# A change to a kernel

A Trainium2 kernel in raw Bass. Each change is traced through the code before it is run; then its result is given, and at the end why.

## The inputs

From the reference program:

~~~python
kernel_name = 'mk_conv_preact_d2_conv_nchw512_r4_bf2af3'
~~~

The reference program's inputs, by name, type and shape:

~~~text
x: float32 [8, 128, 16, 16]
L0_conv_sin: float32 [256, 16]
L0_conv_cos: float32 [256, 16]
L0_conv_w_qkvo: float32 [512, 128]
L0_conv_b_qkvo: float32 [512]
L0_conv_w_lepe: float32 [128, 1, 5, 5]
L0_conv_b_lepe: float32 [128]
L0_conv_w_proj: float32 [128, 128]
L0_conv_b_proj: float32 [128]
L1_conv_norm_w: float32 [128]
L1_conv_norm_b: float32 [128]
L1_conv_W_in: float32 [128, 32]
L1_conv_conv_w: float32 [64, 1, 4]
L1_conv_conv_b: float32 [64]
L1_conv_W_x: float32 [34, 64]
L1_conv_W_dt: float32 [64, 2]
L1_conv_b_dt: float32 [64]
L1_conv_A_log: float32 [64, 16]
L1_conv_D: float32 [64]
L1_conv_W_out: float32 [32, 64]
L1_conv_proj_w: float32 [128, 128]
L1_conv_proj_b: float32 [128]
L1_conv_skip_scale: float32 [1]
~~~

## The kernel

This version passes the check below. Parts that the changes do not touch are left out, as marked.

~~~python
from contextlib import ExitStack
import concourse.bass as bass
from concourse import mybir
F32 = mybir.dt.float32
BF16 = mybir.dt.bfloat16
ALU = mybir.AluOpType
ACT = mybir.ActivationFunctionType
AX_X = mybir.AxisListType.X
P = 128
B, C, H, W = 8, 128, 16, 16
T = H * W
HEADS, HD = 8, 16
Q, CM = 4, 32
DI, DS, DCONV, DTR = 64, 16, 4, 2
GROUPS, SG, DD = 8, 4, 32
# ... lines 16 to 19 left out
ROUNDS = len(PLACES)
# ... lines 21 to 36 left out
def block_kernel(nc, x, w0, w1, cc, out):
    with ExitStack() as ctx:
        def sb(name, shape, dt=F32):
            return ctx.enter_context(nc.sbuf_tensor(name, shape, dt))
        sems = {}
        def S(name):
            if name not in sems:
                sems[name] = ctx.enter_context(nc.semaphore(name))
            return sems[name]
        X = sb("X", [P, B, T])
# ... lines 47 to 50 left out
        wpatch = sb("wpatch", [P, Q * ROUNDS, CM])
        wtap, wtaps = sb("wtap", [P, DI]), sb("wtaps", [P, DCONV, DI])
        wdt = sb("wdt", [P, P])
        negA0, negA = sb("negA0", [P, GROUPS]), sb("negA", [P, GROUPS])
# ... lines 55 to 69 stand in the diff
        x1sq, gi, ga, nv, lnv, rs, ms = (sb(n, [P, w]) for n, w in (
            ("x1sq", T), ("gi", 2), ("ga", 2), ("nv", 1), ("lnv", 1), ("rs", 1), ("ms", 1)))
        xg, sq, lr, rr, xl = (sb(n, [P, T]) for n in ("xg", "sq", "lr", "rr", "xl"))
        XN = [sb(f"XN_{j}", [P, DCONV - 1 + T]) for j in range(2)]
        XN4 = sb("XN4", [P, Q, T])
        xk = [sb(f"xk_{j}", [P, T]) for j in range(2)]
        xs = [sb(f"xs_{j}", [P, 2, T]) for j in range(2)]
        zs = [sb(f"zs_{j}", [P, 2, T]) for j in range(2)]
# ... lines 78 to 82 left out
        Bs, Cs = ([sb(f"{n}_{k}", [P, 4 * T]) for k in range(SG)] for n in ("Bs", "Cs"))
        dec = [sb(f"dec_{j}", [P, 4, T]) for j in range(4)]
        hst = [sb(f"hst_{j}", [P, 4 * T]) for j in range(4)]
        y2 = sb("y2", [P, 2, T])
        sq2, lr2, rr2, xl2 = (sb(n, [P, T]) for n in ("sq2", "lr2", "rr2", "xl2"))
        F0, F1, F2, Y = (ctx.enter_context(nc.psum_tensor(n, [P, 512], F32)) for n in ("F0", "F1", "F2", "Y"))
        DB = ctx.enter_context(nc.psum_tensor("DB", [P, 4, 2 * T], F32))
        DU, BIN = DB[:, 0:2, :], DB[:, 2:4, :]
        def flat(ap):
            return ap.rearrange("p a t -> p (a t)")
        def wt(name, i=0, n=None, rows=P):
            for tile, table in ((W0s, W0), (W1s, W1), (CCs, CC)):
                if name in table:
                    a, w = table[name]
                    n = w if n is None else n
                    return tile[0:rows, a + i:a + i + n]
# ... lines 99 to 104 stand in the diff
        def segment(works, s):
            for work in works:
                while work[1] == s:
                    work[1] = work[2] + next(work[0], IDLE) * work[3] // 8
        def periods(eng, chains, start, unit, finish):
            weights, front, lepe, mid, tail, back, lead = chains
# ... lines 111 to 136 left out
            for left in (2, 1, 0):
                period(B - 1 - left, (B - 1 - left) % 2, ahead=left)
            finish()
            run([begin(back, B - 1, 1)], 0, SEGMENTS)
# ... lines 141 to 149 stand in the diff
        delta_dram = nc.dram_tensor("delta_scratch", [2, DI, 2, 2 * T], F32).ap()
        bc_dram = nc.dram_tensor("bc_scratch", [2, 2, DS, 2 * 2 * T], F32).ap()
# ... lines 152 to 155 left out
        def _(sp):
            sp.dma_start(X[:, 0:1, :], x_dram[:, 0:1, :]).then_inc(S("x0_loaded"), 16)
# ... lines 158 to 161 left out
            sp.dma_start(X[:, 1:, :], x_dram[:, 1:, :]).then_inc(S("x_loaded"), 16)
# ... lines 163 to 192 left out
            def load_bc(b, j, k):
# ... lines 194 to 197 left out
                for which, (copies, sem) in enumerate(((Bs[k], "b_copied"), (Cs[k], "c_copied"))):
                    rows = bc_dram[j, which, SG * k:SG * k + SG]
                    sp.dma_start(copies[:], rows.unsqueeze(0).broadcast_to([DD, SG, 4 * T])).then_inc(
                        S(f"{sem}_{k}"), 16)
            def load_delta(b, j, kg):
# ... lines 203 to 205 left out
                sp.dma_start(flat(dlt[2 * j + kg][:]), rows.unsqueeze(1).broadcast_to([DD, SG, 4 * T])).then_inc(
                    S(f"delta_copied_{kg}"), 16)
            def tail(b, j):
# ... lines 209 to 212 left out
                spill(b, j)
                yield 19
# ... lines 215 to 225 stand in the diff
                sp.wait_ge(S("delta_out"), 16 * 2)
                load_delta(b, j, 1)
                load_bc(b, j, 3)
            def back(b, j):
                yield 31
                sp.wait_ge(S("f2_read"), b + 2)
                sp.dma_start(out_dram[:, bass.ds(b, 1), :], X[:, bass.ds(b, 1), :]).then_inc(S("stored"), 16)
# ... lines 233 to 244 left out
            sp.wait_ge(S("stored"), 16 * B)
        @block.tensor
        def _(pe):
            mm = nc.tensor.matmul
            def setup():
                pe.wait_ge(S("group_loaded"), 16)
                averages(0, 0, 1, F0)
                pe.wait_ge(S("cc_loaded"), 16)
                pe.wait_ge(S("wqkvo_loaded"), 16)
            def averages(k, lo, hi, bank):
                pe.wait_ge(S("gin_ready"), k + 1)
# ... lines 256 to 264 stand in the diff
                mm(F2[:, 0:P], wt("wdt_in", rows=DTR), wt("wdt_out", rows=DTR), start=True, stop=True)
                mm(F2[:, P:P + 1], wt("pw"), wt("lnb"), start=True, stop=True)
                for kg in range(2):
                    last = mm(F2[:, T + P * kg:T + P * kg + P], wt("wout", P * kg, P), wt("center"),
                              start=True, stop=True)
                last.then_inc(S("wprod_done"), 1)
            def front(b, j):
                yield 1
                pe.wait_ge(S("xg0_ready"), b + 1)
                wait(pe, "kvm_ready", b)
                for i in range(2):
# ... lines 276 to 302 stand in the diff
                yield 28
                pe.wait_ge(S("kvT_ready"), b + 1)
                for blk in range(2):
                    last = mm(F0[:, 0:P], KVT[:, blk, :], KVT[:, 2 + blk, :], start=(blk == 0), stop=(blk == 1))
                last.then_inc(S("kv_done"), 1)
            def lepe(b, j):
                for n, (dy, dx) in enumerate(PLACES):
                    yield (24, 25, 26, 26, 28, 29, 29, 29)[n]
                    if n == 0:
                        pe.wait_ge(S("wpatch_ready"), 1)
                        pe.wait_ge(S("v_shifted"), 16 * len(SHIFTS) * (b + 1))
                        wait(pe, "xl_ready", b)
                    at = dy * WP + dx
                    for q in range(Q):
                        img = V4[:, q, at:at + H * WP].rearrange("p (h w) -> p h w", h=H)
                        last = mm(F1[CM * q:CM * q + CM, 0:T], wpatch[:, ROUNDS * q + n, :],
                                  img[:, :, 0:W],
                                  start=(n == 0), stop=(n == ROUNDS - 1))
                last.then_inc(S("lepe_done"), 1)
# ... lines 322 to 335 stand in the diff
                yield 20
                pe.wait_ge(S("sq_ready"), b + 1)
                mm(F1[:, T:2 * T], wt("mean"), sq[:], start=True, stop=True).then_inc(S("var_done"), 1)
            def quarters(half):
                return XN4[:].rearrange("p (a h) t -> p a h t", h=2)[:, :, half, :]
            def tail(b, j):
                yield 3
                pe.wait_ge(S("xn_shifted"), 16 * DCONV * b)
                wait(pe, "bc_ready", b)
                if isinstance(b, int) and b == 1:
                    pe.wait_ge(S("decay_ready"), SG)
                wait(pe, "f2_read", max(1, b - 1) if isinstance(b, int) else b - 1)
                for half in range(2):
                    last = mm(F2[DI * half:DI * half + DI, :], wtap[:], quarters(half), start=True, stop=True)
                last.then_inc(S("xp_done"), 1)
                yield 6
                pe.wait_ge(S("xs_ready"), b + 1)
                for kg in range(2):
                    for i in range(Q):
                        half, qq = divmod(i, 2)
                        last = mm(F2[CM * i:CM * i + CM, T * kg:T * kg + T], wt("wz", CM * kg, CM),
                                  XN4[:, 2 * qq + half, :], start=True, stop=True)
                last.then_inc(S("z_done"), 1)
                yield 8
                pe.wait_ge(S("zs_ready"), b + 1)
                mm(F2[:], wdt[:], flat(xs[j][:]), start=True, stop=True).then_inc(S("dt_done"), 1)
                yield 11
# ... lines 363 to 369 stand in the diff
                    for q in range(Q):
                        qq, half = divmod(q, 2)
                        last = mm(DB[DI * half:DI * half + DI, q, 0:T], wtaps[CM * q:CM * q + CM, k, :],
                                  XN[j][CM * q:CM * q + CM, k:k + T], start=(k == 0), stop=(k == DCONV - 1))
                last.then_inc(S("xp_done"), 1)
                for kg in range(2):
                    for i in range(Q):
                        half, qq = divmod(i, 2)
                        rows = slice(CM * (2 * qq + half), CM * (2 * qq + half) + CM)
# ... lines 379 to 411 stand in the diff
                for half in range(2):
                    p0 = DI * half + DD * kg
# ... lines 414 to 424 stand in the diff
                        half, qq = divmod(i, 2)
# ... lines 426 to 431 stand in the diff
            def start():
                broadcast_du(0, 0, 0)
            def unit(b, j, g, side, more):
                side()
                if g == SG - 1:
# ... lines 437 to 439 left out
                side()
                side()
                if g >= LAG:
                    collect(b, j, g - LAG)
                elif not isinstance(b, int) or b > 0:
# ... lines 445 to 450 stand in the diff
            periods(pe, (weights, front, lepe, mid, tail, back, lead), start, unit, finish)
        @block.scalar
        def _(act):
# ... lines 454 to 456 left out
            act.dma_start(W0s[:, w0_split:], w0[:, w0_split:]).then_inc(S("w0_loaded"), 16)
# ... lines 458 to 465 left out
            def deviations(k, lo, hi):
                act.wait_ge(S("gnv_ready"), k + 1)
                af(gln[:, lo:hi, :], gnv[:, lo:hi, :], ACT.Ln, bias=wt("eps"), scale=-1.0).then_inc(S("gln_ready"), 1)
                act.wait_ge(S("gln_ready"), k + 1)
                af(grs[:, lo:hi, :], gln[:, lo:hi, :], ACT.Exp, scale=-0.5).then_inc(S("grs_ready"), 1)
            def front(b, j):
                yield 0
                act.wait_ge(S("gms_ready"), 1 if isinstance(b, int) and b == 0 else 2)
                af(xg0[:].unsqueeze(1), X[:, bass.ds(b, 1), :], ACT.Identity, bias=gms[:, bass.ds(b, 1), :],
                   scale=grs[:, bass.ds(b, 1), :]).then_inc(S("xg0_ready"), 1)
# ... lines 476 to 484 stand in the diff
                yield 9
                act.wait_ge(S("vo_done"), b + 1)
                wait(act, "lepe_done", b)
                af(vpad[:, 0:WP * WP].rearrange("p (h w) -> p h w", h=WP)[:, PAD:PAD + H, PAD:PAD + W],
                   F0[:, 0:T].rearrange("p (h w) -> p h w", h=H),
                   ACT.Identity, bias=wt("bqkvo", 2, 1)).then_inc(S("vpad_ready"), 1)
                yield 9
                af(vS[:], F0[:, 0:T], ACT.Identity, bias=wt("bqkvo", 2, 1))
                yield 9
                wait(act, "u3_ready", b - 1)
# ... lines 495 to 507 stand in the diff
                af(zS[j][:], lz[:], ACT.Exp, scale=-1.0).then_inc(S("zS_ready"), 1)
                yield 27
                act.wait_ge(S("kvT_done"), b + 1)
                nc.scalar.copy(flat(KVT[:]), F0[:]).then_inc(S("kvT_ready"), 1)
# ... lines 512 to 522 stand in the diff
                yield 18
                act.wait_ge(S("lnv_ready"), b + 1)
                af(rs[:], lnv[:], ACT.Exp, scale=-0.5).then_inc(S("rs_ready"), 1)
                yield 18
                act.wait_ge(S("gms_ready"), 2)
                act.wait_ge(S("ms_ready"), b + 1)
                af(xg[:].unsqueeze(1), X[:, bass.ds(b, 1), :], ACT.Identity, bias=ms[:], scale=rs[:]).then_inc(
# ... lines 530 to 532 left out
                af(sq[:], F1[:, 0:T], ACT.Square).then_inc(S("sq_ready"), 1)
                yield 20
                act.wait_ge(S("var_done"), b + 1)
                af(lr[:], F1[:, T:2 * T], ACT.Ln, bias=wt("eps")).then_inc(S("lr_ready"), 1)
# ... lines 537 to 544 left out
            def tail(b, j):
# ... lines 546 to 561 left out
                af(F2[:], ab[:], ACT.Exp, scale=-1.0).then_inc(S("em_ready"), 1)
                yield 8
                act.wait_ge(S("em_ready"), b + 1)
                wait(act, "cor_ready", b)
                af(um1[:], F2[:], ACT.Identity, bias=1.0)
                yield 8
                wait(act, "dl1_ready", b)
                af(lnu[:], F2[:], ACT.Ln, bias=1.0).then_inc(S("lnu_ready"), 1)
                yield 11
                act.wait_ge(S("bc_done"), b + 1)
                wait(act, "bc_out", 16 * b)
                nc.scalar.copy(bc[:], F2[0:2 * 2 * DS, :]).then_inc(S("bc_ready"), 1)
                yield 19
# ... lines 575 to 581 stand in the diff
                    rows = slice(DI * half, DI * half + DI)
                    last = af(xs[j][rows], DB[rows, half::2, 0:T], ACT.Silu, bias=wt("convb")[rows])
                last.then_inc(S("xs_ready"), 1)
# ... lines 585 to 591 stand in the diff
                af(um1[:], ab[:], ACT.Exp, scale=-1.0).then_inc(S("em_ready"), 1)
# ... lines 593 to 599 stand in the diff
                yield 25
                act.wait_ge(S("xc2_done"), b + 1)
                af(sq2[:], F2[:, 0:T], ACT.Square).then_inc(S("sq2_ready"), 1)
                yield 31
                act.wait_ge(S("var2_done"), b + 1)
                af(lr2[:], F2[:, T:2 * T], ACT.Ln, bias=wt("eps")).then_inc(S("lr2_ready"), 1)
# ... lines 606 to 611 stand in the diff
                    for half, bank in enumerate((Y, F2)):
                        last = af(dec[g][:, 2 * half:2 * half + 2, 1:T],
                                  bank[:].rearrange("p (a t) -> p a t", a=2)[:, :, 1:T], ACT.Exp,
                                  scale=negA[:, g:g + 1])
                    last.then_inc(S("decay_ready"), 1)
                    return
                wait(act, "h_ready", GROUPS * b + g - 3)
                if g % SG == 0:
                    act.wait_ge(S(f"delta_copied_{g // SG}"), 16 * (b + g // SG))
                af(dec[g % 4][:, :, 1:T], dlt[2 * j + g // SG][:, :, 1:T], ACT.Exp, scale=negA[:, g:g + 1]).then_inc(
# ... lines 622 to 626 left out
            def unit(b, j, g, side, more):
                side()
                side()
                if g + LEAD < GROUPS:
                    if not isinstance(b, int) or b > 0 or g + LEAD >= SG:
                        decay(b, j, g + LEAD)
                elif more:
                    decay(b + 1, 1 - j, g + LEAD - GROUPS)
# ... lines 635 to 643 stand in the diff
            setup()
            periods(act, (weights, front, lepe, mid, tail, back, lead), start, unit, lambda: None)
        @block.gpsimd
        def _(pool):
            tt = nc.gpsimd.tensor_tensor
# ... lines 649 to 651 left out
            for tile in dec:
                nc.gpsimd.memset(tile[:, :, 0:1], 0.0).then_inc(S("borders_zero"), 1)
            pool.wait_ge(S("w0_loaded"), 16)
# ... lines 655 to 666 stand in the diff
                yield 12
                pool.wait_ge(S("u2_ready"), b + 1)
                pool.wait_ge(S("o_ready"), b + 1)
                tt(u3[:], u2[:], oS[j][:], ALU.mult).then_inc(S("u3_ready"), 1)
            def tail(b, j):
                yield 13
                pool.wait_ge(S("cor_ready"), b + 1)
                tt(dl1[:], lnu[:], cor[:], ALU.subtract).then_inc(S("dl1_ready"), 1)
                yield 13
                pool.wait_ge(S("dl1_ready"), b + 1)
                wait(pool, "delta_out", 16 * 2 * b)
                tt(delta[:], dl1[:], rl[:], ALU.add).then_inc(S("delta_ready"), 1)
                pool.wait_ge(S("delta_ready"), b + 1)
                wait(pool, "du_bc", 2 * (b - 1))
                tt(du[j][:], delta[:], flat(xs[j][:]), ALU.mult).then_inc(S("du_ready"), 1)
            def lead(b, j):
                yield from ()
            def back(b, j):
                yield from ()
            def unit(b, j, g, side, more):
# ... lines 687 to 696 stand in the diff
                yield from ()
            periods(pool, (weights, front, lepe, mid, tail, back, lead), lambda: None, unit, lambda: None)
        @block.vector
        def _(dve):
# ... lines 701 to 721 left out
            def variances(k, lo, hi, bank):
# ... lines 723 to 727 left out
                v.tensor_tensor(gsq[:, lo:hi, :], averages, averages, ALU.mult).then_inc(S("gsq_ready"), 1)
# ... lines 729 to 731 left out
            def offsets(k, lo, hi):
                dve.wait_ge(S("grs_ready"), k + 1)
                v.scalar_tensor_tensor(out=gms[:, lo:hi, :], in0=gavg[:, lo:hi, 0:1], scalar=-1.0,
                                       in1=grs[:, lo:hi, :], op0=ALU.mult, op1=ALU.mult).then_inc(S("gms_ready"), 1)
            def weights(b, j):
                yield 0
                dve.wait_ge(S("w0_loaded"), 16)
                dve.wait_ge(S("w1_loaded"), 32)
# ... lines 740 to 772 stand in the diff
                v.tensor_reduce(nmx[:], F0[:, 0:T], AX_X, ALU.max, negate=True).then_inc(S("nmx_ready"), 1)
                yield 19
                dve.wait_ge(S("exp_eff"), b + 1)
                v.reciprocal(rE[:], sumE[:]).then_inc(S("rE_ready"), 1)
# ... lines 777 to 789 stand in the diff
                v.tensor_tensor(KVM[j][:], F0[:, 0:P], wt("head"), ALU.mult).then_inc(S("kvm_ready"), 1)
            def lepe(b, j):
                yield from ()
            def mid(b, j):
                yield 11
                dve.wait_ge(S("res_done"), b + 1)
                dve.wait_ge(S("zS_ready"), b + 1)
                v.tensor_tensor(u1[:], F1[:, T:2 * T], zS[j][:], ALU.mult).then_inc(S("u1_ready"), 1)
                yield 11
                dve.wait_ge(S("lepe_done"), b + 1)
# ... lines 800 to 813 stand in the diff
                                       op0=ALU.mult, op1=ALU.subtract).then_inc(S("nv_ready"), 1)
                yield 18
                dve.wait_ge(S("rs_ready"), b + 1)
                wait(dve, "xg_ready", b)
                v.scalar_tensor_tensor(out=ms[:], in0=ga[:, 0:1], scalar=-1.0, in1=rs[:],
                                       op0=ALU.mult, op1=ALU.mult).then_inc(S("ms_ready"), 1)
                yield 22
                dve.wait_ge(S("rr_ready"), b + 1)
                v.scalar_tensor_tensor(out=xl[:], in0=F1[:, 0:T], scalar=wt("lnw"), in1=rr[:],
                                       op0=ALU.mult, op1=ALU.mult).then_inc(S("xl_ready"), 1)
            def tail(b, j):
                yield 12
                dve.wait_ge(S("lnu_ready"), b + 1)
                wait(dve, "dl1_ready", b)
# ... lines 828 to 837 stand in the diff
                v.tensor_tensor(cor[:], dl1[:], um1[:], ALU.subtract).then_inc(S("cor_ready"), 1)
# ... lines 839 to 843 left out
                v.tensor_tensor(delta[:], dl1[:], rl[:], ALU.add).then_inc(S("delta_ready"), 1)
                dve.wait_ge(S("delta_ready"), b + 1)
                v.tensor_tensor(du[j][:], delta[:], flat(xs[j][:]), ALU.mult).then_inc(S("du_ready"), 1)
# ... lines 847 to 877 stand in the diff
            periods(dve, (weights, front, lepe, mid, tail, back, lead), lambda: None, unit, lambda: None)
def kernel(**inputs):
    import numpy as np
# ... lines 881 to 894 left out
    for n, (py, px) in enumerate(PLACES):
        for k, (y, x) in enumerate(PATCH):
            tap = (py + y, px + x)
            if tap not in placed and 0 <= min(tap) and max(tap) < KS:
                placed.add(tap)
                wlepe[k, :, :, n] = a["L0_conv_w_lepe"][:, 0, tap[0], tap[1]].reshape(Q, CM).T
    wlepe = wlepe.reshape(P, Q * ROUNDS)
    w0 = pack(W0, W0_COLS, {
# ... lines 903 to 909 stand in the diff
    wz[DCONV - 1] = W_in[DI:].T
    for kg in range(2):
        for q in range(Q):
            i = 2 * (q % 2) + q // 2
            wout[CM * q:CM * q + CM, kg, CM * i:CM * i + CM] = W_out[:, CM * kg:CM * kg + CM]
    wbc = np.zeros((2, DI, 2, 2 * DS), f)
    for half in range(2):
# ... lines 917 to 919 left out
    w1 = pack(W1, W1_COLS, {
# ... lines 921 to 923 left out
        "convt": np.tile(a["L1_conv_conv_w"][:, 0, :].T.reshape(1, DCONV * DI), (P, 1)),
        "wzr": np.tile(W_in[DI:].T, (Q, 1)), "convb": col(both(a["L1_conv_conv_b"])),
# ... lines 926 to 931 left out
    ident = np.eye(P, dtype=f)
    head = (c[:, None] // HD == c[None] // HD).astype(f)
    rot = np.zeros((P, P), f)
# ... lines 935 to 955 left out
~~~

## The check

Each version is built for the chip and then run in the instruction-level simulator with its race detector on. The run must end, and the outputs must be finite and agree with the reference within bounds. A version can fail by a data race, a semaphore race, a deadlock, NaN or inf, wrong values, a read of memory that it has not written, or a refusal by the build. The simulator fills memory that was never written with NaN and refuses most reads of bytes that still belong to an earlier tile.

## Change 1, to the kernel above

~~~diff
--- before.py
+++ after.py
@@ -55,15 +55,15 @@
         bout = sb("bout", [P, 1])
         cwout = sb("cwout", [P, 2, P])
         dsel = sb("dsel", [P, 4, CM])
-        xg0, e_qk, r_qk = sb("xg0", [P, T]), sb("e_qk", [P, 2, T]), sb("r_qk", [P, 2, T])
+        xg0, r_qk = sb("xg0", [P, T]), sb("r_qk", [P, 2, T])
         QK, kraw = sb("QK", [P, 2, T]), sb("kraw", [P, T])
-        qsum, Mq, nmx, Ex, sumE, rE, ksum, Mk = (sb(n, [P, w]) for n, w in (
-            ("qsum", 1), ("Mq", P), ("nmx", 1), ("Ex", T), ("sumE", 1), ("rE", 1), ("ksum", 1), ("Mk", P)))
+        qsum, Mq, nmx, sumE, rE, ksum, Mk = (sb(n, [P, w]) for n, w in (
+            ("qsum", 1), ("Mq", P), ("nmx", 1), ("sumE", 1), ("rE", 1), ("ksum", 1), ("Mk", P)))
         vS, oS = sb("vS", [P, T]), [sb(f"oS_{j}", [P, T]) for j in range(2)]
         vpad = sb("vpad", [P, WP * WP + SHIFTS[-1]])
         V4 = sb("V4", [P, Q, WP * WP])
-        t1, t2 = sb("t1", [P, 2, T]), sb("t2", [P, 2, T])
-        QKR = [sb(f"QKR_{j}", [P, 2, T]) for j in range(2)]
+        tq, tk = sb("tq", [P, 2, T]), sb("tk", [P, 2, T])
+        QR = [sb(f"QR_{j}", [P, T]) for j in range(2)]
         lz, zS = sb("lz", [P, T]), [sb(f"zS_{j}", [P, T]) for j in range(2)]
         KVT, KVM = sb("KVT", [P, 4, P]), [sb(f"KVM_{j}", [P, P]) for j in range(2)]
         u1, u2, u3 = sb("u1", [P, T]), sb("u2", [P, T]), sb("u3", [P, T])
@@ -99,6 +99,10 @@
         def wait(eng, name, count):
             if not isinstance(count, int) or count > 0:
                 eng.wait_ge(S(name), count)
+        def halved(b):
+            return isinstance(b, int) and b >= B - HALVED
+        def halves(tile, half):
+            return tile[:, 2 * T * half:2 * T * half + 2 * T]
         def begin(chain, b, j, at=0, rate=8):
             steps = chain(b, j)
             return [steps, at + next(steps, IDLE) * rate // 8, at, rate]
@@ -141,9 +145,10 @@
         SIDES = 4
         SEGMENTS = SIDES * GROUPS
         IDLE = 100 * SEGMENTS
-        PROLOGUE = (((113, 8),), ((59, 4),), ((48, 3), (81, 8), (116, 6)), ((0, 12), (43, 7), (72, 13), (98, 14)), ((15, 6), (39, 11), (85, 7), (112, 10)), ((35, 6),))
-        START = 110
+        PROLOGUE = (((110, 8),), ((64, 8),), ((44, 8), (80, 8), (108, 8)), ((20, 8), (55, 8), (80, 8), (108, 8)), ((17, 8), (44, 8), (81, 8), (108, 8)), ((30, 8),))
+        START = 108
         LAG = 1
+        HALVED = 2
         LEAD = 2
         v_dram = nc.dram_tensor("v_scratch", [P, WP * WP + SHIFTS[-1]], F32).ap()
         xn_dram = nc.dram_tensor("xn_scratch", [P, DCONV - 1 + T], F32).ap()
@@ -215,11 +220,11 @@
                 load_delta(b, j, 0)
                 load_delta(b, j, 1)
             def lead(b, j):
-                yield 1
+                yield 12
                 sp.wait_ge(S("bc_ready"), b + 1)
                 sp.dma_start(bc_dram[j].rearrange("w s (h n) -> h (w s) n", h=2), bc[:]).then_inc(S("bc_out"), 16)
                 load_bc(b, j, 0)
-                yield 15
+                yield 14
                 spill(b, j)
                 load_bc(b, j, 1)
                 load_bc(b, j, 2)
@@ -256,9 +261,9 @@
                 mm(bank[:, 0:2 * (hi - lo)], wt("group"), gin[:, lo:hi, :].rearrange("p b s -> p (b s)"),
                    start=True, stop=True).then_inc(S("gavg_done"), 1)
             def weights(b, j):
-                yield 5
+                yield 2
                 averages(1, 1, B, F2)
-                yield 6
+                yield 2
                 pe.wait_ge(S("gavg_ready"), 2)
                 pe.wait_ge(S("w0_loaded"), 16)
                 pe.wait_ge(S("w1_loaded"), 32)
@@ -276,27 +281,31 @@
                     last = mm(F0[:, T * i:T * i + T], wt("wqkvo", C * i, C), xg0[:], start=True, stop=True)
                 last.then_inc(S("qk_done"), 1)
                 yield 9
-                pe.wait_ge(S("qk_act"), 2 * b + 2)
+                pe.wait_ge(S("q_ready"), b + 1)
+                pe.wait_ge(S("k_ready"), b + 1)
                 for i in range(2):
                     last = mm(F0[:, T * i:T * i + T], wt("wqkvo", C * (2 + i), C), xg0[:], start=True, stop=True)
                 last.then_inc(S("vo_done"), 1)
                 yield 12
-                pe.wait_ge(S("k_ready"), b + 1)
                 pe.wait_ge(S("mq_ready"), b + 1)
                 pe.wait_ge(S("o_ready"), b + 1)
                 mm(F0[:, 0:T], Mq[:], kraw[:], start=True, stop=True).then_inc(S("eff_done"), 1)
-                yield 19
-                pe.wait_ge(S("kk_ready"), b + 1)
-                mm(F0[:], wt("rot"), flat(QK[:]), start=True, stop=True).then_inc(S("rot_done"), 1)
                 yield 22
                 pe.wait_ge(S("mk_ready"), b + 1)
-                pe.wait_ge(S("t2_ready"), b + 1)
                 mm(F0[:, 0:T], Mk[:], QK[:, 0, :], start=True, stop=True).then_inc(S("den_done"), 1)
-                yield 23
-                pe.wait_ge(S("rope_ready"), b + 1)
+                yield 22
+                pe.wait_ge(S("tq_ready"), b + 1)
+                for which, turn in enumerate(("ident", "rot")):
+                    last = mm(F0[:, T:2 * T], wt(turn), tq[:, which, :], start=(which == 0), stop=(which == 1))
+                last.then_inc(S("rope_done"), 1)
+                yield 24
                 pe.wait_ge(S("lz_ready"), b + 1)
+                pe.wait_ge(S("qr_ready"), b + 1)
+                pe.wait_ge(S("tk_ready"), b + 1)
                 for blk in range(2):
-                    nc.tensor.transpose(F0[:, P * blk:P * blk + P], QKR[j][:, 1, P * blk:P * blk + P], wt("ident"))
+                    for which, turn in enumerate(("ident", "rot")):
+                        mm(F0[:, P * blk:P * blk + P], tk[:, which, P * blk:P * blk + P], wt(turn),
+                           start=(which == 0), stop=(which == 1))
                     last = nc.tensor.transpose(F0[:, 2 * P + P * blk:3 * P + P * blk], vS[:, P * blk:P * blk + P],
                                                wt("ident"))
                 last.then_inc(S("kvT_done"), 1)
@@ -322,14 +331,19 @@
             def mid(b, j):
                 yield 9
                 pe.wait_ge(S("kvm_ready"), b + 1)
-                pe.wait_ge(S("rope_ready"), b + 1)
-                mm(F1[:, T:2 * T], KVM[j][:], QKR[j][:, 0, :], start=True, stop=True).then_inc(S("res_done"), 1)
+                pe.wait_ge(S("qr_ready"), b + 1)
+                mm(F1[:, T:2 * T], KVM[j][:], QR[j][:], start=True, stop=True).then_inc(S("res_done"), 1)
+                yield 12
+                pe.wait_ge(S("gms_ready"), 2)
+                pe.wait_ge(S("u2_ready"), b + 1)
+                mm(F1[:, T:2 * T], wt("ident"), X[:, bass.ds(b, 1), :].rearrange("p b t -> p (b t)"), start=True,
+                   stop=False)
                 yield 12
                 pe.wait_ge(S("u3_ready"), b + 1)
-                mm(F1[:, 0:T], wt("wproj"), u3[:], start=True, stop=True).then_inc(S("proj_done"), 1)
+                mm(F1[:, T:2 * T], wt("wproj"), u3[:], start=False, stop=True).then_inc(S("proj_done"), 1)
                 yield 17
                 pe.wait_ge(S("gi_ready"), b + 1)
-                mm(F1[:, T:T + 2], wt("groupsum"), gi[:], start=True, stop=True).then_inc(S("g2_done"), 1)
+                mm(F1[:, 0:2], wt("groupsum"), gi[:], start=True, stop=True).then_inc(S("g2_done"), 1)
                 yield 19
                 pe.wait_ge(S("xg_ready"), b + 1)
                 mm(F1[:, 0:T], wt("center"), xg[:], start=True, stop=True).then_inc(S("xc_done"), 1)
@@ -363,7 +377,7 @@
                 pe.wait_ge(S("cor_ready"), b + 1)
                 mm(F2[0:2 * 2 * DS, :], wt("wBC"), flat(xs[j][:]), start=True, stop=True).then_inc(S("bc_done"), 1)
             def lead(b, j):
-                yield 0
+                yield 3
                 pe.wait_ge(S("xn_ready"), b + 1)
                 pe.wait_ge(S("weights_ready"), 1)
                 for k in range(DCONV):
@@ -379,33 +393,45 @@
                         last = mm(Y[CM * i:CM * i + CM, T * kg:T * kg + T], wt("wzr", CM * kg, CM)[rows],
                                   XN[j][rows, DCONV - 1:], start=True, stop=True)
                 last.then_inc(S("z_done"), 1)
-                yield 7
+                yield 6
                 pe.wait_ge(S("f2_read"), 1)
                 pe.wait_ge(S("xs_ready"), b + 1)
                 mm(F2[:], wdt[:], flat(xs[j][:]), start=True, stop=True).then_inc(S("dt_done"), 1)
                 mm(BIN[0:2 * 2 * DS, 1, :], wt("wBC"), flat(xs[j][:]), start=True, stop=True).then_inc(S("bc_done"), 1)
-                yield 21
+                yield 11
                 pe.wait_ge(S("zs_ready"), b + 1)
                 pe.wait_ge(S("delta_ready"), b + 1)
                 for half, bank in enumerate((Y, F2)):
                     last = mm(bank[:], wt("pick")[DI * half:DI * half + DD], delta[DI * half:DI * half + DD, :],
                               start=True, stop=True)
                 last.then_inc(S("delta_bc"), 1)
-            def back(b, j):
-                yield 18
-                pe.wait_ge(S("y2_ready"), b + 1)
+            def skip(b, j):
                 pe.wait_ge(S("xk_ready"), b + 1)
                 pe.wait_ge(S("f2_read"), b + 1)
                 pe.wait_ge(S("bc_ready"), min(b + 3, B) if isinstance(b, int) else b + 3)
-                for kg in range(2):
-                    mm(F2[:, 0:T], cwout[:, kg, :], y2[:, kg, :], start=(kg == 0), stop=False)
-                mm(F2[:, 0:T], wt("center"), xk[j][:], start=False, stop=True).then_inc(S("xc2_done"), 1)
+                mm(F2[:, 0:T], wt("center"), xk[j][:], start=True, stop=False)
+            def back(b, j):
+                if isinstance(b, int) and b == B - 1:
+                    pe.wait_ge(S("y2_ready"), b + 1)
+                    mm(F2[:, 0:T], cwout[:, 1, :], y2[:, 1, :], start=False, stop=True).then_inc(S("xc2_done"), 1)
+                yield 18
+                if not (isinstance(b, int) and b == B - 1):
+                    skip(b, j)
+                    pe.wait_ge(S("y2_ready"), b + 1)
+                    for kg in range(2):
+                        last = mm(F2[:, 0:T], cwout[:, kg, :], y2[:, kg, :], start=False, stop=(kg == 1))
+                    last.then_inc(S("xc2_done"), 1)
                 yield 26
                 pe.wait_ge(S("sq2_ready"), b + 1)
                 mm(F2[:, T:2 * T], wt("mean"), sq2[:], start=True, stop=True).then_inc(S("var2_done"), 1)
                 yield 29
                 pe.wait_ge(S("xl2_ready"), b + 1)
-                mm(F2[:, 0:T], wt("pw"), xl2[:], start=True, stop=True).then_inc(S("proj2_done"), 1)
+                last_batch = isinstance(b, int) and b == B - 1
+                done = mm(F2[:, 0:T], wt("pw"), xl2[:], start=True, stop=last_batch)
+                if not last_batch:
+                    done = mm(F2[:, 0:T], wt("ident"), X[:, bass.ds(b, 1), :].rearrange("p b t -> p (b t)"),
+                              start=False, stop=True)
+                done.then_inc(S("proj2_done"), 1)
             def broadcast_du(b, j, kg):
                 pe.wait_ge(S("du_ready"), b + 1)
                 wait(pe, "b_ready", GROUPS * b + SG * kg)
@@ -414,11 +440,14 @@
                     last = mm(DU[:, half, :], wt("pick")[p0:p0 + DD], du[j][p0:p0 + DD, :], start=True, stop=True)
                 last.then_inc(S("du_bc"), 1)
             def collect(b, j, g):
-                pe.wait_ge(S("hc_ready"), GROUPS * b + g + 1)
+                u = GROUPS * b + g
+                pe.wait_ge(S("hc_ready"), u + 1 if not halved(b) else u)
                 if isinstance(b, int) and b == 0 and g == 0:
                     pe.wait_ge(S("decay_ready"), SG)
                 if g == 0:
                     wait(pe, "y2_ready", b)
+                if isinstance(b, int) and b == B - 1 and g == SG:
+                    pe.wait_ge(S("y2_half"), 1)
                 kg = g // 4
                 if g % 4 == 0:
                     for i in range(Q):
@@ -426,6 +455,10 @@
                         mm(Y[CM * i:CM * i + CM, T * kg:T * kg + T], dsel[:, 2 * half + kg, :], xs[j][:, qq, :],
                            start=True, stop=False)
                 for i in range(Q):
+                    if halved(b) and i == 0:
+                        pe.wait_ge(S("hc_half"), u - GROUPS * (B - HALVED) + 1)
+                    if halved(b) and i == Q // 2:
+                        pe.wait_ge(S("hc_ready"), u + 1)
                     last = mm(Y[CM * i:CM * i + CM, T * kg:T * kg + T], wt("place"),
                               hst[g % 4][:, T * i:T * i + T], start=False, stop=(g % 4 == 3))
                 last.then_inc(S("y_summed"), 1)
@@ -445,6 +478,9 @@
                     collect(b - 1, 1 - j, GROUPS + g - LAG)
                 side()
             def finish():
+                skip(B - 1, 1)
+                pe.wait_ge(S("y2_half"), 1)
+                mm(F2[:, 0:T], cwout[:, 0, :], y2[:, 0, :], start=False, stop=False)
                 for g in range(GROUPS - LAG, GROUPS):
                     collect(B - 1, 1, g)
             setup()
@@ -476,9 +512,12 @@
                 yield 2
                 act.wait_ge(S("qk_done"), b + 1)
                 for i in range(2):
-                    bias, src = wt("bqkvo", i, 1), F0[:, T * i:T * i + T]
-                    af(e_qk[:, i, :], src, ACT.Exp, bias=bias)
-                    af(r_qk[:, i, :], src, ACT.Relu, bias=bias).then_inc(S("qk_act"), 1)
+                    af(r_qk[:, i, :], F0[:, T * i:T * i + T], ACT.Relu, bias=wt("bqkvo", i, 1)).then_inc(
+                        S("qk_relu"), 1)
+                for i in range(2):
+                    act.wait_ge(S("qk_relu"), 2 * b + i + 1)
+                    src = F0[:, T * i:T * i + T]
+                    af(src, src, ACT.Exp, bias=wt("bqkvo", i, 1)).then_inc(S("qk_act"), 1)
                 yield 8
                 act.wait_ge(S("q_ready"), b + 1)
                 af(Mq[:], wt("headq"), ACT.Copy, scale=qsum[:]).then_inc(S("mq_ready"), 1)
@@ -495,13 +534,15 @@
                 af(oS[j][:], F0[:, T:2 * T], ACT.Identity, bias=wt("bqkvo", 3, 1)).then_inc(S("o_ready"), 1)
                 yield 16
                 act.wait_ge(S("nmx_ready"), b + 1)
-                af(Ex[:], F0[:, 0:T], ACT.Exp, bias=nmx[:], accum_out=sumE[:]).then_inc(S("exp_eff"), 1)
+                af(F0[:, T:2 * T], F0[:, 0:T], ACT.Exp, bias=nmx[:], accum_out=sumE[:]).then_inc(S("exp_eff"), 1)
                 yield 18
                 act.wait_ge(S("kk_ready"), b + 1)
                 af(Mk[:], wt("head"), ACT.Copy, scale=ksum[:]).then_inc(S("mk_ready"), 1)
                 yield 20
-                act.wait_ge(S("den_done"), b + 1)
+                act.wait_ge(S("rope_done"), b + 1)
                 wait(act, "u1_ready", b - 1)
+                wait(act, "res_done", b - 1)
+                nc.scalar.copy(QR[j][:], F0[:, T:2 * T]).then_inc(S("qr_ready"), 1)
                 af(lz[:], F0[:, 0:T], ACT.Ln, bias=wt("zeps")).then_inc(S("lz_ready"), 1)
                 yield 27
                 act.wait_ge(S("lz_ready"), b + 1)
@@ -512,11 +553,13 @@
             def lepe(b, j):
                 yield from ()
             def mid(b, j):
-                yield 12
+                yield 13
+                act.wait_ge(S("proj_done"), b + 1)
+                wait(act, "g2_done", b)
+                af(x1sq[:], F1[:, T:2 * T], ACT.Square, bias=wt("bproj"), accum_out=gi[:, 1:2])
                 act.wait_ge(S("gms_ready"), 2)
-                act.wait_ge(S("x1_ready"), b + 1)
-                af(x1sq[:].unsqueeze(1), X[:, bass.ds(b, 1), :], ACT.Square, accum_out=gi[:, 1:2]).then_inc(
-                    S("gi_ready"), 1)
+                af(X[:, bass.ds(b, 1), :], F1[:, T:2 * T].unsqueeze(1), ACT.Identity, bias=wt("bproj"),
+                   accum_out=gi[:, 0:1]).then_inc(S("gi_ready"), 1)
                 yield 18
                 act.wait_ge(S("nv_ready"), b + 1)
                 af(lnv[:], nv[:], ACT.Ln, bias=wt("eps"), scale=-1.0).then_inc(S("lnv_ready"), 1)
@@ -575,7 +618,7 @@
                 wait(act, "xc2_done", b - 1)
                 af(xk[j][:], XN[j][:, DCONV - 1:], ACT.Copy, scale=wt("skip")).then_inc(S("xk_ready"), 1)
             def lead(b, j):
-                yield 0
+                yield 5
                 nc.scalar.preload_act_table_set("silu_and_others")
                 act.wait_ge(S("xp_done"), b + 1)
                 for half in range(2):
@@ -585,7 +628,7 @@
                 act.wait_ge(S("z_done"), b + 1)
                 af(flat(zs[j][:]), Y[:], ACT.Silu).then_inc(S("zs_ready"), 1)
                 nc.scalar.preload_act_table_set("natural_log_exp_and_others")
-                yield 15
+                yield 7
                 act.wait_ge(S("dt_done"), b + 1)
                 af(ab[:], F2[:], ACT.Abs, bias=wt("bdt")).then_inc(S("abs_ready"), 1)
                 act.wait_ge(S("abs_ready"), b + 1)
@@ -593,7 +636,7 @@
                 act.wait_ge(S("em_ready"), b + 1)
                 af(lnu[:], um1[:], ACT.Ln, bias=1.0).then_inc(S("lnu_ready"), 1)
                 af(rl[:], F2[:], ACT.Relu, bias=wt("bdt")).then_inc(S("rl_ready"), 1)
-                yield 16
+                yield 19
                 wait(act, "xc2_done", b - 1)
                 af(xk[j][:], XN[j][:, DCONV - 1:], ACT.Copy, scale=wt("skip")).then_inc(S("xk_ready"), 1)
             def back(b, j):
@@ -606,6 +649,13 @@
                 yield 31
                 act.wait_ge(S("lr2_ready"), b + 1)
                 af(rr2[:], lr2[:], ACT.Exp, scale=-0.5).then_inc(S("rr2_ready"), 1)
+                yield 31
+                if isinstance(b, int) and b == B - 1:
+                    return
+                act.wait_ge(S("gms_ready"), 2)
+                act.wait_ge(S("proj2_done"), b + 1)
+                af(X[:, bass.ds(b, 1), :], F2[:, 0:T].unsqueeze(1), ACT.Identity, bias=bout[:]).then_inc(
+                    S("f2_read"), 1)
             def decay(b, j, g):
                 if isinstance(b, int) and b == 0 and g < SG:
                     act.wait_ge(S("delta_bc"), 1)
@@ -635,9 +685,9 @@
                 side()
                 side()
             def weights(b, j):
-                yield 0
+                yield 4
                 deviations(1, 1, B)
-                yield 14
+                yield 13
                 act.wait_ge(S("w0_loaded"), 16)
                 act.wait_ge(S("w1_loaded"), 32)
                 af(negA0[:], wt("alog"), ACT.Exp).then_inc(S("expA"), 1)
@@ -655,12 +705,11 @@
             def front(b, j):
                 yield 18
                 pool.wait_ge(S("kk_ready"), b + 1)
-                tt(t1[:], QK[:], wt("cos").unsqueeze(1).broadcast_to([P, 2, T]), ALU.mult).then_inc(S("t1_ready"), 1)
-                yield 21
-                pool.wait_ge(S("t1_ready"), b + 1)
-                pool.wait_ge(S("t2_ready"), b + 1)
-                wait(pool, "res_done", b - 1)
-                tt(QKR[j][:], t1[:], t2[:], ALU.add).then_inc(S("rope_ready"), 1)
+                wait(pool, "kvT_done", b)
+                turns = wt("cos", 0, 2 * T).rearrange("p (a t) -> p a t", a=2)
+                tt(tq[:], QK[:, 0:1, :].broadcast_to([P, 2, T]), turns, ALU.mult).then_inc(S("tq_ready"), 1)
+                yield 19
+                tt(tk[:], QK[:, 1:2, :].broadcast_to([P, 2, T]), turns, ALU.mult).then_inc(S("tk_ready"), 1)
             def lepe(b, j):
                 yield from ()
             def mid(b, j):
@@ -687,10 +736,18 @@
                 side()
                 side()
                 u = GROUPS * b + g
-                pool.wait_ge(S("h_ready"), u + 1)
                 if g < SG:
                     pool.wait_ge(S(f"c_copied_{g}"), 16 * (b + 1))
-                tt(hst[g % 4][:], hst[g % 4][:], Cs[g % SG][:], ALU.mult).then_inc(S("hc_ready"), 1)
+                if halved(b):
+                    for half, (done, signal) in enumerate((("h_half", "hc_half"), ("h_ready", "hc_ready"))):
+                        if half == 1 and u == GROUPS * B - 1:
+                            break
+                        pool.wait_ge(S(done), u + 1 - (1 - half) * GROUPS * (B - HALVED))
+                        part = halves(hst[g % 4], half)
+                        tt(part, part, halves(Cs[g % SG], half), ALU.mult).then_inc(S(signal), 1)
+                else:
+                    pool.wait_ge(S("h_ready"), u + 1)
+                    tt(hst[g % 4][:], hst[g % 4][:], Cs[g % SG][:], ALU.mult).then_inc(S("hc_ready"), 1)
                 side()
                 side()
             def weights(b, j):
@@ -740,33 +797,33 @@
                 v.tensor_tensor(wpatch[:], wt("ident32").unsqueeze(1).broadcast_to([P, Q * ROUNDS, CM]),
                                 wt("wlepe").unsqueeze(2).broadcast_to([P, Q * ROUNDS, CM]), ALU.mult).then_inc(
                                     S("wpatch_ready"), 1)
-                yield 1
+                yield 0
                 moments(1, 1, B)
-                yield 6
+                yield 5
                 variances(1, 1, B, F2)
-                yield 7
+                yield 8
                 offsets(1, 1, B)
-                yield 8
+                yield 9
                 v.tensor_tensor(wtap[:], wt("wxp"), wt("convw"), ALU.mult)
                 v.tensor_tensor(wtaps[:], wt("convt").rearrange("p (k d) -> p k d", k=DCONV),
                                 wt("wxp").unsqueeze(1).broadcast_to([P, DCONV, DI]), ALU.mult)
                 v.tensor_scalar(dsel[:].rearrange("p a m -> p (a m)"), wt("ident"), wt("D"), None, ALU.mult).then_inc(
                     S("weights_ready"), 1)
-                yield 9
+                yield 10
                 dve.wait_ge(S("wprod_done"), 1)
                 v.tensor_tensor(wdt[:], F2[:, 0:P], wt("half"), ALU.mult)
                 v.tensor_copy(flat(cwout[:]), F2[:, T:2 * T])
                 v.tensor_tensor(bout[:], F2[:, P:P + 1], wt("pb"), ALU.add).then_inc(S("f2_read"), 1)
-                yield 22
+                yield 11
                 dve.wait_ge(S("expA"), 1)
                 v.tensor_scalar(negA[:], negA0[:], -1.0, None, ALU.mult).then_inc(S("negA_ready"), 1)
             def front(b, j):
                 yield 5
                 dve.wait_ge(S("qk_act"), 2 * b + 2)
-                v.scalar_tensor_tensor(out=QK[:, 0, :], in0=e_qk[:, 0, :], scalar=1.0, in1=r_qk[:, 0, :],
+                v.scalar_tensor_tensor(out=QK[:, 0, :], in0=F0[:, 0:T], scalar=1.0, in1=r_qk[:, 0, :],
                                        op0=ALU.min, op1=ALU.add, accum_out=qsum[:]).then_inc(S("q_ready"), 1)
                 yield 5
-                v.scalar_tensor_tensor(out=kraw[:], in0=e_qk[:, 1, :], scalar=1.0, in1=r_qk[:, 1, :],
+                v.scalar_tensor_tensor(out=kraw[:], in0=F0[:, T:2 * T], scalar=1.0, in1=r_qk[:, 1, :],
                                        op0=ALU.min, op1=ALU.add).then_inc(S("k_ready"), 1)
                 yield 14
                 dve.wait_ge(S("eff_done"), b + 1)
@@ -777,13 +834,8 @@
                 yield 19
                 dve.wait_ge(S("rE_ready"), b + 1)
                 dve.wait_ge(S("k_ready"), b + 1)
-                v.scalar_tensor_tensor(out=QK[:, 1, :], in0=Ex[:], scalar=rE[:], in1=kraw[:],
+                v.scalar_tensor_tensor(out=QK[:, 1, :], in0=F0[:, T:2 * T], scalar=rE[:], in1=kraw[:],
                                        op0=ALU.mult, op1=ALU.mult, accum_out=ksum[:]).then_inc(S("kk_ready"), 1)
-                yield 21
-                dve.wait_ge(S("w0_loaded"), 16)
-                dve.wait_ge(S("rot_done"), b + 1)
-                v.tensor_tensor(t2[:], F0[:].rearrange("p (a t) -> p a t", a=2),
-                                wt("sin").unsqueeze(1).broadcast_to([P, 2, T]), ALU.mult).then_inc(S("t2_ready"), 1)
                 yield 29
                 dve.wait_ge(S("kv_done"), b + 1)
                 wait(dve, "res_done", b - 1)
@@ -800,14 +852,9 @@
                 dve.wait_ge(S("u1_ready"), b + 1)
                 v.scalar_tensor_tensor(out=u2[:], in0=F1[:, 0:T], scalar=wt("blepe"), in1=u1[:],
                                        op0=ALU.add, op1=ALU.add).then_inc(S("u2_ready"), 1)
-                yield 14
-                dve.wait_ge(S("proj_done"), b + 1)
-                xb = X[:, bass.ds(b, 1), :]
-                v.scalar_tensor_tensor(out=xb, in0=F1[:, 0:T].unsqueeze(1), scalar=wt("bproj"), in1=xb,
-                                       op0=ALU.add, op1=ALU.add, accum_out=gi[:, 0:1]).then_inc(S("x1_ready"), 1)
-                yield 16
+                yield 17
                 dve.wait_ge(S("g2_done"), b + 1)
-                v.tensor_copy(ga[:], F1[:, T:T + 2]).then_inc(S("ga_ready"), 1)
+                v.tensor_copy(ga[:], F1[:, 0:2]).then_inc(S("ga_ready"), 1)
                 yield 17
                 dve.wait_ge(S("ga_ready"), b + 1)
                 v.scalar_tensor_tensor(out=nv[:], in0=ga[:, 0:1], scalar=ga[:, 0:1], in1=ga[:, 1:2],
@@ -828,10 +875,10 @@
                 v.scalar_tensor_tensor(out=cor[:], in0=um1[:], scalar=1.0, in1=F2[:],
                                        op0=ALU.subtract, op1=ALU.subtract).then_inc(S("cor_ready"), 1)
             def lead(b, j):
-                yield 6
+                yield 11
                 dve.wait_ge(S("bc_done"), b + 1)
                 v.tensor_copy(bc[:], BIN[0:2 * 2 * DS, 1, :]).then_inc(S("bc_ready"), 1)
-                yield 16
+                yield 12
                 dve.wait_ge(S("em_ready"), b + 1)
                 v.tensor_scalar(dl1[:], um1[:], 1.0, -1.0, ALU.add, ALU.add).then_inc(S("u_ready"), 1)
                 dve.wait_ge(S("u_ready"), b + 1)
@@ -847,31 +894,64 @@
             def back(b, j):
                 yield 4
                 dve.wait_ge(S("y_summed"), GROUPS * (b + 1))
-                v.tensor_tensor(flat(y2[:]), Y[:], flat(zs[j][:]), ALU.mult).then_inc(S("y2_ready"), 1)
+                if isinstance(b, int) and b == B - 1:
+                    v.tensor_tensor(y2[:, 1, :], Y[:, T:2 * T], zs[j][:, 1, :], ALU.mult).then_inc(S("y2_ready"), 1)
+                else:
+                    v.tensor_tensor(flat(y2[:]), Y[:], flat(zs[j][:]), ALU.mult).then_inc(S("y2_ready"), 1)
                 yield 29
                 dve.wait_ge(S("rr2_ready"), b + 1)
                 v.scalar_tensor_tensor(out=xl2[:], in0=F2[:, 0:T], scalar=wt("lnw"), in1=rr2[:],
                                        op0=ALU.mult, op1=ALU.mult).then_inc(S("xl2_ready"), 1)
                 yield 30
+                if not (isinstance(b, int) and b == B - 1):
+                    return
                 dve.wait_ge(S("proj2_done"), b + 1)
                 xb = X[:, bass.ds(b, 1), :]
                 v.scalar_tensor_tensor(out=xb, in0=F2[:, 0:T].unsqueeze(1), scalar=bout[:], in1=xb,
                                        op0=ALU.add, op1=ALU.add).then_inc(S("f2_read"), 1)
             def unit(b, j, g, side, more):
                 u = GROUPS * b + g
+                first = GROUPS * (B - HALVED)
                 if g % SG == 0:
                     dve.wait_ge(S("du_bc"), 2 * b + g // SG + 1)
                 if g < SG:
                     dve.wait_ge(S(f"b_copied_{g}"), 16 * (b + 1))
-                wait(dve, "h_ready", u)
-                v.tensor_tensor(flat(BIN), flat(DU), Bs[g % SG][:], ALU.mult).then_inc(S("b_ready"), 1)
-                side()
-                side()
-                dve.wait_ge(S("b_ready"), u + 1)
-                dve.wait_ge(S("decay_ready"), u + 1)
-                wait(dve, "y_summed", u - 3)
-                v.tensor_tensor_scan(hst[g % 4][:], flat(dec[g % 4][:]), flat(BIN), 0.0,
-                                     ALU.mult, ALU.add).then_inc(S("h_ready"), 1)
+                if halved(b):
+                    for half, (done, signal) in enumerate((("h_half", "b_half"), ("h_ready", "b_ready"))):
+                        if half == 1 or u == first:
+                            dve.wait_ge(S("h_ready"), u)
+                        else:
+                            dve.wait_ge(S("h_half"), u - first)
+                        v.tensor_tensor(BIN[:, half, :], DU[:, half, :], halves(Bs[g % SG], half), ALU.mult).then_inc(
+                            S(signal), 1)
+                else:
+                    wait(dve, "h_ready", u)
+                    v.tensor_tensor(flat(BIN), flat(DU), Bs[g % SG][:], ALU.mult).then_inc(S("b_ready"), 1)
+                side()
+                if isinstance(b, int) and b == B - 1 and g == SG + 1:
+                    dve.wait_ge(S("y_summed"), GROUPS * b + SG)
+                    dve.wait_ge(S("xc2_done"), b)
+                    v.tensor_tensor(y2[:, 0, :], Y[:, 0:T], zs[j][:, 0, :], ALU.mult).then_inc(S("y2_half"), 1)
+                side()
+                if halved(b):
+                    dve.wait_ge(S("b_half"), u - first + 1)
+                    dve.wait_ge(S("decay_ready"), u + 1)
+                    dve.wait_ge(S("y_summed"), u - 3)
+                    v.tensor_tensor_scan(halves(hst[g % 4], 0), flat(dec[g % 4][:, 0:2, :]), BIN[:, 0, :], 0.0,
+                                         ALU.mult, ALU.add).then_inc(S("h_half"), 1)
+                    dve.wait_ge(S("b_ready"), u + 1)
+                    v.tensor_tensor_scan(halves(hst[g % 4], 1), flat(dec[g % 4][:, 2:4, :]), BIN[:, 1, :], 0.0,
+                                         ALU.mult, ALU.add).then_inc(S("h_ready"), 1)
+                    if u == GROUPS * B - 1:
+                        dve.wait_ge(S("h_ready"), u + 1)
+                        part = halves(hst[g % 4], 1)
+                        v.tensor_tensor(part, part, halves(Cs[g % SG], 1), ALU.mult).then_inc(S("hc_ready"), 1)
+                else:
+                    dve.wait_ge(S("b_ready"), u + 1)
+                    dve.wait_ge(S("decay_ready"), u + 1)
+                    wait(dve, "y_summed", u - 3)
+                    v.tensor_tensor_scan(hst[g % 4][:], flat(dec[g % 4][:]), flat(BIN), 0.0,
+                                         ALU.mult, ALU.add).then_inc(S("h_ready"), 1)
                 side()
                 side()
             setup()
@@ -903,7 +983,7 @@
         "wqkvo": a["L0_conv_w_qkvo"].T, "bqkvo": a["L0_conv_b_qkvo"].reshape(4, C).T,
         "wlepe": wlepe, "blepe": col(a["L0_conv_b_lepe"]),
         "wproj": a["L0_conv_w_proj"].T, "bproj": col(a["L0_conv_b_proj"]),
-        "cos": np.tile(a["L0_conv_cos"].T, (HEADS, 1)), "sin": np.tile(a["L0_conv_sin"].T, (HEADS, 1))})
+        "cos": np.tile(a["L0_conv_cos"].T, (HEADS, 1)), "sin": np.tile(a["L0_conv_sin"].T.reshape(HD // 2, 2, T)[:, ::-1].reshape(HD, T), (HEADS, 1))})
     W_in, W_x, W_out = a["L1_conv_W_in"], a["L1_conv_W_x"], a["L1_conv_W_out"]
     wout = np.zeros((P, 2, P), f)
     wz = np.zeros((DCONV, CM, DI), f)
~~~

### Trace

1. Hunks in order.
 - Buffers: `e_qk`, `Ex`, `t1`, `t2`, `QKR` go; `tq`, `tk`, `QR` come.
 - Helpers `halved`, `halves`; new `PROLOGUE`, `START`, `HALVED = 2`. `lead` yields move on all engines.
 - PE front: rope becomes ident/rot matmuls into F0, and K is rotated while transposed.
 - PE mid: residual `X` goes through F1[T:2T]; `g2` moves to F1[0:2].
 - PE back: `skip`, residual in F2, last batch split by `y2_half`.
 - `collect`: `hc_half` and `hc_ready` per half; `finish` opens F2.
 - ACT: Exp in place in F0, `Ex` into F0[T:2T], `QR` copy, `X` written from F1 and F2, `f2_read` from ACT.
 - Pool: `tq`, `tk`; C product in halves, with `break` at u = 63.
 - DVE: weights yields, F0 operands, `y2_half`, halved products and scans, last C half with `hc_ready`.
 - Host: `sin` pairs swapped.

2. F0 in front. PE writes q, k. ACT Relu reads both (`qk_relu` 2b+1, 2b+2), then Exp overwrites F0 and raises `qk_act`. DVE waits `qk_act` 2b+2 and reads F0 as its single PSUM input. Could PE overwrite early? `pe.wait_ge(S("q_ready"), b + 1)` and `k_ready` precede the v/o matmuls, so no. `eff` waits `o_ready`, which ACT raises after its reads of v. `Ex` lands in F0[T:2T], already read by `o_ready`. DVE reads it after `exp_eff`. `den` waits `mk_ready`, hence `kk_ready`, hence that read.

3. Rope. PE waits `tq_ready`, and two matmuls accumulate in F0[T:2T]. The start clears the bank's bits, but `den` is finished and bits are not data. ACT waits `rope_done`, copies `QR`, then makes `lz`; PE waits `lz_ready`, `qr_ready` and `tk_ready` before writing the K blocks. Each K block is start, then accumulate, with nothing between. tk.T @ rot equals the transpose of rot.T @ tk, so the order is right. `tq` is rewritten only after `kvT_done` b, and `QR[j]` after `res_done` b-1. `wt("cos", 0, 2 * T)` needs `sin` directly after `cos`. The table and `rot` are left out; the host dictionary lists them in that order, and swapping pairs fits adjacent-pair rotation.

4. Mid residual. `mm(F1[:, T:2T], ident, X, start=True, stop=False)` and `wproj` with start=False both stand at `yield 12`. `while work[1] == s` runs both at once, so no other PE write to F1 can clear the bits between them. `u2_ready` implies `u1` has read `res`. ACT waits `proj_done`, squares F1 + bproj, then writes X with the sum. `gi_ready` comes from the later ACT instruction, and PE's `g2` into F1[0:2] waits for it. The old wait on `g2_done` b protects `gi`. `xc` overwrites F1[0:T] after `xg_ready`, behind `ga_ready`. No conflict is left there.

5. Back and `f2_read`. DVE adds 1 in weights, ACT adds one for b = 0..6, DVE adds the ninth. Can these swap? `skip` makes PE wait `f2_read` b+1 before the group leading to `proj2_done` b+1, so each increment follows the previous one. `bout` is covered by the same chain. The group center, cwout 0, cwout 1 stands unbroken in the middle batches.

6. Last batch, b = 7. DVE at g = 5 waits `y_summed` 60 and `xc2_done` 7, then reads Y[0:T] and raises `y2_half`. PE's collect(g = 4), in unit 5, waits `y2_half` before writing the same bank. Deadlock? y_summed 60 comes from unit 4's collect, and xc2_done 7 from PE segment 18; both precede, so it runs. `finish` opens F2 with `skip`, adds half 0, and the Y collects use another bank. `back` then adds half 1 before its first yield, at `begin`, which follows `finish()`.

7. Weights and lead yields. DVE weights 11 waits `expA` from ACT 13; ACT between needs DVE front steps at 5 at most, if front 0 starts with it. ACT 4 waits DVE 5, which needs `qk_act` from ACT 2. PE 2 also waits DVE 5. No cycle appears, though `periods` is partly left out.

8. Halved units, first = 48. At u = 48, both product halves wait `h_ready` 48. Scan 0 waits `b_half` 1 and raises `h_half` 1; scan 1 raises `h_ready` 49. At u = 55, half 0 waits `h_half` 7 and half 1 `h_ready` 55. Each BIN half is 512 fp32, one bank, and each scan starts on a zero border of `dec`. Pool waits `h_half` u-47 and `h_ready` u+1. PE at i = 0 waits `hc_half` u-47, and at i = 2 `hc_ready` u+1. The numbers agree.

9. The end of that loop: u = 63. Pool does half 0 and leaves at `if half == 1 and u == GROUPS * B - 1`. DVE does half 1, `v.tensor_tensor(part, part, halves(Cs[g % SG], 1), ...)`, with `then_inc(S("hc_ready"), 1)`. Does DVE see Cs[3] loaded? `y_summed` 60 implies collect u = 59, whose Pool product waited `c_copied_3`. That read is ordered.

10. Question: is DVE's `hc_ready` increment ordered after Pool's 63 increments? DVE at u = 63 waits `h_half` 15, `h_ready` 63, `b_half` 16, `decay_ready` 64, `y_summed` 60, `b_ready` 64 and `h_ready` 64. Only `y_summed` leads to Pool's products of this batch, and 60 covers Pool's products through u = 59. DVE's side steps at 29 wait `rr2_ready`, reached through PE's `var2` at segment 26; that stands before PE's collect of u = 62 in unit 7. So Pool's second-half increments for at least u = 62 are unordered with DVE's.

11. Consequence. PE's collect(62) at i = 2 has `pe.wait_ge(S("hc_ready"), u + 1)`, that is 63. It is met by Pool's 63rd increment, or by 62 from Pool plus DVE's one. In the second case PE reads hst[2]'s upper half before Pool multiplied it by C. The `hc_half` wait covers only the lower half. Timing makes Pool likely first, since DVE still has products and scans to do, but no semaphore says so. Before the change Pool alone raised `hc_ready`.

12. Among the other shared counters, `f2_read` is ordered by step 5, and `delta_ready` moves from DVE to Pool through `cor_ready`. `hc_ready` alone is raised by two engines without order.

13. Weighing: space shrinks, operands are legal, and the PSUM groups and bank uses close on printed lines. The `hc_ready` handover at u = 62/63 does not close. With a race detector on, the forecast is a semaphore race, met near the end of the run. The doubt is whether the detector objects when the simulated order happens to be the right one.

Verdict before the run: it fails with a semaphore race (chance of passing: 36 in 100).

### Result

The version failed with a semaphore race.

~~~text
SemaphoreRace: DVE (I-3291) increments semaphore 125:hc_ready from 63 to 64 and is not ordered after PE (I-1453)'s wait for it >= 62, which can be met by Pool (I-2516) (incremented it to 62) and also by this update: on hardware the wait may pass after either.
~~~

## Trying a fix

Steps 10 and 11 found this: Pool's increment to 62 and DVE's from 63 to 64 share `hc_ready` without order, so either can meet PE's wait for 62. DVE must follow all 63 Pool increments; a wait before its last product keeps PE's counts as they are.

~~~diff
--- before.py
+++ after.py
@@ -944,4 +944,5 @@
                                          ALU.mult, ALU.add).then_inc(S("h_ready"), 1)
                     if u == GROUPS * B - 1:
+                        dve.wait_ge(S("hc_ready"), u)
                         dve.wait_ge(S("h_ready"), u + 1)
                         part = halves(hst[g % 4], 1)
~~~

At u = 63 DVE waits for `hc_ready` 63: 48 whole products and 15 second halves, all from Pool. Its own increment then follows every increment that PE's waits for 62 and 63 count. Pool's 63rd needs `h_ready` 63, which DVE raised one unit earlier, so no cycle arises. `f2_read` is ordered through `proj2_done`. The remaining risk is a second fault that this message hid, in the last batch or in left-out lines. Chance of passing: 88 in 100.

The patched version passed the check.

The pass confirms that one DVE wait closes this race; nothing was run on a chip. It cures the fault. One statement needs correction: "Steps 10 and 11 found this" credits them with the wait for 62, where step 11 names the wait for 63. The patch gives up the overlap of DVE's last product with Pool's upper half of u = 62.

## Why change 1 failed

The rule comes from the message and from how a counting wait works: an increment that a wait did not count is safe if it is ordered after the wait, or after the increments that the wait counted. The new `dve.wait_ge(S("hc_ready"), u)` supplies the second order. Before the change, the order of Pool's own increments protected PE's waits.

Step 10 stops short by one unit. `rr2_ready` follows PE's `var2_done` work at segment 26, which stands after collect(60) but before collect(61) in PE's order, so u = 61 is open too. The wait is likely the one at `i == Q // 2` in collect(61); the entry wait of collect(62) asks for the same count.

A chip could be harmed by timing: PE could read the upper half of hst[1] before Pool multiplies it by Cs. This was not run.

The trace in hindsight. The forecast was right, and step 10 decided it: of DVE's own waits at u = 63, only `y_summed` 60 leads to Pool's products of this batch.

Two slips did not touch the verdict: step 1 says that `lead` yields move on all engines, but Pool's `lead` has none, and step 4 calls the wait on `g2_done` `b` old, but the change adds it. The pair that step 11 follows, at the wait for 63, races by the same arithmetic.

The result settles the doubt in step 13 about whether the checker objects when the simulated order is right: the count rose in order, and it still objected. Steps 3 and 7 rested partly on left-out lines (the table and `periods`); the patched version's pass raises no objection to either.

To carry over. When part of a loop's work moves to another engine but keeps the same counting semaphore, check that the new increment is ordered after every earlier wait on that semaphore that it could help meet, or after the increments which that wait counts; otherwise add a wait that orders it after one of the two, or give the new engine its own semaphore.
